# A change to a kernel

A Trainium2 kernel in Tile. Each change is traced through the code before it is run; then its result is given, and at the end why.

## The inputs

The reference program's inputs, by name, type and shape:

~~~text
x: float32 [8, 64, 512]
ctx_1024: float32 [8, 1601, 256]
L0_xattn_Wq: float32 [512, 2048]
L0_xattn_Wk: float32 [256, 2048]
L0_xattn_Wv: float32 [256, 2048]
L0_xattn_Wo: float32 [2048, 512]
L0_xattn_gq: float32 [128]
L0_xattn_gk: float32 [128]
L0_attn_w_attn: float32 [512, 1536]
L0_attn_b_attn: float32 [1536]
L0_attn_w_proj: float32 [512, 512]
L0_attn_b_proj: float32 [512]
L0_ffn_w_gate_up: float32 [4096, 512]
L0_ffn_w_proj: float32 [512, 2048]
~~~

## The kernel

This version passes the check below.

~~~python
from contextlib import ExitStack
import concourse.bass as bass
import concourse.tile as tile
from concourse import bass_utils, mybir
from concourse.bass import ts
from concourse.masks import make_identity
from concourse._compat import with_exitstack
F32 = mybir.dt.float32
BF = mybir.dt.bfloat16
FR = mybir.dt.float32r
AF = mybir.ActivationFunctionType
ALU = mybir.AluOpType
AX = mybir.AxisListType
PSUM = bass.MemoryType.PSUM
DRAM = bass.MemoryType.DRAM
P = 128
NEG = -1.0e30
SCALE_MIN = 1.0011717677116394e-08
EPS = 1.0e-5
EPS_F32 = 1.1920928955078125e-07
@with_exitstack
def perceiver_kernel(
    ctx: ExitStack,
    tc: tile.TileContext,
    x: bass.AP,
    cx: bass.AP,
    wq: bass.AP,
    wk: bass.AP,
    wv: bass.AP,
    wo: bass.AP,
    gq: bass.AP,
    gk: bass.AP,
    w_attn: bass.AP,
    b_attn: bass.AP,
    w_aproj: bass.AP,
    b_aproj: bass.AP,
    w_gu: bass.AP,
    w_fproj: bass.AP,
    out: bass.AP,
):
    nc = tc.nc
    B, S, D = x.shape
    KV, C = cx.shape[1:]
    INNER = wq.shape[1]
    HD = gq.shape[0]
    H = INNER // HD
    G = 2
    HG = H // G
    NT = B * S
    NTT = NT // P
    ND = D // P
    NC = C // P
    NJ = (KV + P - 1) // P
    TAIL = KV - (NJ - 1) * P
    FF = w_fproj.shape[1]
    NF = FF // P
    AH = 16
    AD = D // AH
    W = HG * S
    def rows(j):
        return TAIL if j == NJ - 1 else P
    xf = x.rearrange("b s d -> (b s) d")
    outf = out.rearrange("b s d -> (b s) d")
    nc.scalar.preload_act_table_set("natural_log_exp_and_others")
    const = ctx.enter_context(tc.tile_pool(name="const", bufs=1))
    small = ctx.enter_context(tc.tile_pool(name="small", bufs=4))
    big = ctx.enter_context(tc.tile_pool(name="big", bufs=4))
    wkv = ctx.enter_context(tc.tile_pool(name="wkv", bufs=2))
    dram = ctx.enter_context(tc.tile_pool(name="dram", bufs=1, space=DRAM))
    ident = const.tile([P, P], F32, name="ident")
    make_identity(nc, ident)
    identb = const.tile([P, P], BF, name="identb")
    nc.vector.tensor_copy(identb, ident)
    ones = const.tile([P, 1], F32, name="ones")
    nc.vector.memset(ones, 1.0)
    ones_r = const.tile([P, P], FR, name="ones_r")
    nc.vector.tensor_copy(ones_r, ones.to_broadcast([P, P]))
    eps_t = const.tile([P, 1], F32, name="eps_t")
    nc.vector.memset(eps_t, EPS)
    eps32_t = const.tile([P, 1], F32, name="eps32_t")
    nc.vector.memset(eps32_t, EPS_F32)
    zero_t = const.tile([P, 1], F32, name="zero_t")
    nc.vector.memset(zero_t, 0.0)
    fw = dram.tile([3 * NF, P, 4, P], BF, name="fw")
    def rsqrt_into(dst, src, scale, eps_tile):
        n = dst.shape[0]
        nc.scalar.activation(dst, src, AF.Ln, bias=eps_tile[:n], scale=scale)
        nc.scalar.activation(dst, dst, AF.Exp, bias=zero_t[:n], scale=-0.5)
    def sum_rows(out_, parts):
        for i, part in enumerate(parts):
            nc.tensor.matmul(
                out_, ones_r, part, start=(i == 0), stop=(i == len(parts) - 1)
            )
    def normalise(src, t, work):
        st = small.tile([P, 6], F32, tag="st", name="st")
        nc.vector.bn_stats(st, src[:, t, :])
        mv = small.tile([P, 2], F32, tag="mv", name="mv")
        nc.vector.bn_aggr(mv, st)
        rstd = small.tile([P, 1], F32, tag="rstd", name="rstd")
        rsqrt_into(rstd, mv[:, 1:2], 1.0, eps_t)
        xn = work.tile([P, D], F32, tag="xn", name="xn", bufs=2)
        nc.vector.tensor_scalar(
            xn, src[:, t, :], mv[:, 0:1], rstd, ALU.subtract, ALU.mult
        )
        return xn
    def split(hi, lo, src):
        nc.scalar.copy(hi, src)
        nc.vector.tensor_tensor(lo, src, hi.bitcast(F32), ALU.subtract)
    wk_sb = [wkv.tile([P, NC, HG * HD], F32, tag="w", name=f"wk{g}") for g in range(G)]
    a_sb = [
        [big.tile([P, HG, NT], F32, tag="A", name=f"a{g}{c}") for c in range(NC)]
        for g in range(G)
    ]
    xs = ctx.enter_context(ExitStack())
    ctxp = xs.enter_context(tc.tile_pool(name="ctxp", bufs=1, side="right"))
    cxn, cxT = {}, {}
    def load_context(b, j):
        r = rows(j)
        t = ctxp.tile([P, C], F32, tag="cxn", name="cxn", bufs=16)
        nc.sync.dma_start(t[:r, :], cx[b, j * P : j * P + r, :])
        cxn[b, j] = t
    NB = 4 * NC
    NJF = NJ - 1
    cxB = {}
    def load_blocks(b, q):
        t = ctxp.tile([P, NC, 16, 32], F32, tag="cxB", name="cxB", bufs=2)
        src = cx[b, 4 * q * P : 4 * (q + 1) * P, :].rearrange(
            "(ki kj) (c ci cj) -> ci kj c ki cj", kj=32, c=NC, cj=32
        )
        for i in range(4):
            nc.sync.dma_start(t[32 * i : 32 * i + 32], src[i])
        cxB[b, q] = t
    cxP = const.tile([P, NC, B, TAIL], F32, name="cxP")
    krP = const.tile([P, B, H], F32, name="krP")
    def load_tails(qp):
        t = qp.tile([P, B, C], F32, tag="wq3", name="cxt")
        nc.sync.dma_start(
            t[:TAIL], cx[:, NJF * P :, :].rearrange("b k c -> k b c")
        )
        return t
    def key_roots(ct, g, kr, new_kp, new_ksq):
        r = kr.shape[0]
        ssq = small.tile([P, HG], F32, tag="ssq", name="ssq")
        for p in range(HG // 4):
            kp = new_kp()
            for c in range(NC):
                nc.tensor.matmul(
                    kp[:r].rearrange("p h d -> p (h d)"),
                    ct(c),
                    wk_sb[g][:, c, ts(p, 4 * HD)],
                    start=(c == 0),
                    stop=(c == NC - 1),
                )
            ksq = new_ksq()
            nc.scalar.activation(ksq[:r], kp[:r], AF.Square)
            nc.vector.tensor_reduce(ssq[:r, ts(p, 4)], ksq[:r], AX.X, ALU.add)
        rsqrt_into(kr, ssq[:r], 1.0 / HD, eps_t)
    def tail_roots(i, g, new_kp, new_ksq):
        flat = cxP.rearrange("p c b k -> p c (b k)")
        n0, n1 = i * P, min((i + 1) * P, B * TAIL)
        kr = small.tile([P, HG], F32, tag="krt", name="krt")[: n1 - n0]
        key_roots(lambda c: flat[:, c, n0:n1], g, kr, new_kp, new_ksq)
        for b in range(B):
            a, e = max(n0, b * TAIL), min(n1, (b + 1) * TAIL)
            if a < e:
                nc.sync.dma_start(
                    krP[a - b * TAIL : e - b * TAIL, b, ts(g, HG)], kr[a - n0 : e - n0, :]
                )
    n_tails = (B * TAIL + P - 1) // P
    with tc.tile_pool(name="qphase", bufs=1) as qp, tc.tile_pool(
        name="qps", bufs=2, space=PSUM
    ) as ps:
        cxt = load_tails(qp)
        def load_wk(g, p):
            cols = slice(4 * HD * p, 4 * HD * (p + 1))
            nc.sync.dma_start(
                wk_sb[g][:, :, cols],
                wk[:, g * HG * HD : (g + 1) * HG * HD][:, cols].rearrange(
                    "(c p) n -> p c n", p=P
                ),
            )
        for p in range(HG // 4):
            load_wk(0, p)
        x_sb = qp.tile([P, NTT, D], F32, name="x_sb")
        for t in range(NTT):
            nc.sync.dma_start(x_sb[:, t, :], xf[ts(t, P), :])
        gq_t = const.tile([P, 1], F32, name="gq_t")
        gk_t = const.tile([P, 1], F32, name="gk_t")
        nc.scalar.dma_start(gq_t, gq.rearrange("(p o) -> p o", o=1))
        nc.scalar.dma_start(gk_t, gk.rearrange("(p o) -> p o", o=1))
        wq_sb = []
        def load_wq(i):
            t = qp.tile([P, ND, 4 * HD], F32, tag=f"wq{i}", name=f"wq{i}")
            nc.sync.dma_start(
                t, wq[:, ts(i, 4 * HD)].rearrange("(c p) n -> p c n", p=P)
            )
            wq_sb.append(t)
        load_wq(0)
        load_wq(1)
        for p in range(HG // 4):
            load_wk(1, p)
        load_wq(2)
        load_blocks(0, 0)
        xT = qp.tile([P, ND, NT], F32, name="xT_q")
        gqk = const.tile([P, 1], F32, name="gqk")
        nc.vector.scalar_tensor_tensor(
            gqk, gq_t, float(HD) ** -0.5, gk_t, ALU.mult, ALU.mult
        )
        wkT, qraw, qr = {}, {}, {}
        def transpose_wk(h):
            g, hg = divmod(h, HG)
            tp = ps.tile([P, NC, P], F32, tag="tp", name="tp_wk")
            for c in range(NC):
                nc.tensor.transpose(tp[:, c, :], wk_sb[g][:, c, ts(hg, HD)], ident)
            wkT[h] = qp.tile([P, NC, P], F32, tag="wkT", name="wkT", bufs=3)
            nc.scalar.activation(wkT[h], tp, AF.Copy, scale=gqk)
        def queries(h):
            qps = ps.tile([P, NT], F32, tag="q", name="qps")
            for c in range(ND):
                nc.tensor.matmul(
                    qps,
                    wq_sb[h // 4][:, c, ts(h % 4, HD)],
                    xT[:, c, :],
                    start=(c == 0),
                    stop=(c == ND - 1),
                )
            qraw[h] = qp.tile([P, NT], F32, tag="qraw", name="qraw", bufs=3)
            nc.vector.tensor_copy(qraw[h], qps)
            qsq = qp.tile([P, NT], F32, tag="qsq", name="qsq", bufs=2)
            nc.scalar.activation(qsq, qraw[h], AF.Square)
            qr[h] = [
                qp.tile([P, NT], FR, tag=n_, name=n_, bufs=2) for n_ in ("qhi", "qlo")
            ]
            split(*qr[h], qsq)
        def query_roots(h):
            qss = ps.tile([P, NT], F32, tag="ss", name="qss", bufs=1)
            sum_rows(qss, qr[h])
            qr[h] = qp.tile([P, NT], F32, tag="qr", name="qr", bufs=2)
            rsqrt_into(qr[h], qss, 1.0 / HD, eps_t)
        def score_weights(h):
            g, hg = divmod(h, HG)
            for c in range(NC):
                aps = ps.tile([P, NT], F32, tag="a", name="aps")
                nc.tensor.matmul(aps, wkT[h][:, c, :], qraw[h], start=True, stop=True)
                nc.vector.tensor_tensor(a_sb[g][c][:, hg, :], aps, qr[h], ALU.mult)
            for kept in (wkT, qraw, qr):
                kept.pop(h)
        with tc.manual_schedule(engines={mybir.EngineType.PE}):
            for b in range(B):
                tp = ps.tile([P, NC, P], F32, tag="tp", name="tp_cx")
                for c in range(NC):
                    nc.tensor.transpose(
                        tp[:, c, :TAIL], cxt[:TAIL, b, ts(c, P)], ident[:TAIL, :TAIL]
                    )
                (nc.scalar.copy if b % 2 else nc.vector.tensor_copy)(
                    cxP[:, :, b, :], tp[:, :, :TAIL]
                )
            load_wq(3)
            for i in range(n_tails):
                tail_roots(
                    i,
                    0,
                    lambda: ps.tile([P, 4, HD], F32, tag="a", name="kp"),
                    lambda: qp.tile([P, 4, HD], F32, tag="ksq", name="ksq", bufs=2),
                )
                if i > 0:
                    t = i - 1
                    xn = normalise(x_sb, t, qp)
                    tp = ps.tile([P, ND, P], F32, tag="tp", name="tp_ln")
                    for c in range(ND):
                        nc.tensor.transpose(tp[:, c, :], xn[:, ts(c, P)], ident)
                    nc.scalar.copy(xT[:, :, ts(t, P)], tp)
            transpose_wk(0)
            for h in range(H + 1):
                if h < H:
                    queries(h)
                if h + 1 < H:
                    transpose_wk(h + 1)
                if h > 0:
                    query_roots(h - 1)
                    score_weights(h - 1)
    ps = ctx.enter_context(
        tc.tile_pool(name="ps", bufs=2, space=PSUM, reuse_waits="tile")
    )
    work = ctx.enter_context(tc.tile_pool(name="work", bufs=2))
    fq = xs.enter_context(tc.tile_pool(name="fq", bufs=1, side="right"))
    quantised = {}
    def quantise(u):
        if u < 2 * NF:
            src = w_gu[ts(u, P), :]
        else:
            hb, dt = divmod(u - 2 * NF, ND)
            src = w_fproj[ts(dt, P), ts(hb, 512)]
        wf = fq.tile([P, 512], F32, tag="wf", name="wf", bufs=2)
        nc.sync.dma_start(wf, src)
        aw = fq.tile([P, 8, 64], BF, tag="aw", name="aw")
        nc.scalar.activation(aw.rearrange("p g k -> p (g k)"), wf, AF.Abs)
        sg = fq.tile([P, 8, 64], BF, tag="sg", name="sg")
        nc.scalar.activation(sg.rearrange("p g k -> p (g k)"), wf, AF.Sign)
        tot = small.tile([P, 8], F32, tag="tot", name="tot")
        nc.vector.tensor_reduce(tot, aw, AX.X, ALU.add)
        scl = small.tile([P, 8], BF, tag="scl", name="scl")
        nc.vector.tensor_scalar(scl, tot, 1.0 / 64, SCALE_MIN, ALU.mult, ALU.max)
        thr = small.tile([P, 8], F32, tag="thr", name="thr")
        nc.vector.tensor_scalar(thr, scl, 257.0 / 512, None, ALU.mult)
        m = fq.tile([P, 8, 64], BF, tag="m", name="m")
        nc.vector.tensor_tensor(
            m, aw, thr.unsqueeze(2).to_broadcast([P, 8, 64]), ALU.is_gt
        )
        nd = fq.tile([P, 8, 64], BF, tag="nd", name="nd")
        nc.vector.tensor_tensor(
            nd, aw, scl.unsqueeze(2).to_broadcast([P, 8, 64]), ALU.subtract
        )
        nc.gpsimd.tensor_tensor(nd, aw, nd, ALU.subtract)
        nc.gpsimd.tensor_tensor(m, m, sg, ALU.mult)
        nc.gpsimd.tensor_tensor(m, nd, m, ALU.mult)
        quantised[u] = m
    def put_by(u):
        rf = quantised.pop(u).rearrange("p g k -> p (g k)")
        tp = ps.tile([P, 4, P], BF, tag="m", name="tp_fw")
        for c in range(4):
            nc.tensor.transpose(tp[:, c, :], rf[:, ts(c, P)], identb)
        wT = fq.tile([P, 4, P], BF, tag="wT", name="wT")
        nc.scalar.copy(wT, tp)
        nc.sync.dma_start(fw[u], wT)
    def transpose_context(b, j):
        q, k = divmod(j, 4)
        if (b, q) not in cxB:
            load_blocks(b, q)
        t = ctxp.tile([P, NC, P], F32, tag="cxT", name="cxT", bufs=14)
        for c in range(NC):
            nc.vector.transpose(
                t[:, c, :],
                cxB[b, q][:, c, 4 * k : 4 * k + 4].rearrange("p k j -> p (k j)"),
            )
        cxT[b, j] = t
    NU = B * G
    s_sb, mx, mB, den, rB, yps = {}, {}, {}, {}, {}, {}
    def new_kp():
        return ps.tile([P, 4, HD], F32, tag="k", name="kp")
    def new_ksq():
        return work.tile([P, 4, HD], F32, tag="t2", name="ksq", bufs=12)
    def keys_and_scores(u, j):
        b, g = divmod(u, G)
        r = rows(j)
        if j < NJF:
            ct = cxT[b, j]
            kr = small.tile([P, HG], F32, tag="kr", name="kr")
            key_roots(lambda c: ct[:, c, :], g, kr, new_kp, new_ksq)
        else:
            ct = cxP[:, :, b, :]
            kr = krP[:, b, ts(g, HG)]
        sp = ps.tile([P, HG, S], F32, tag="s", name="sp")
        for c in range(NC):
            nc.tensor.matmul(
                sp[:r],
                ct[:, c, :r],
                a_sb[g][c][:, :, ts(b, S)],
                start=(c == 0),
                stop=(c == NC - 1),
            )
        s = work.tile([P, HG, S], F32, tag="s", name="s", bufs=16)
        nc.vector.tensor_tensor(
            s[:r], sp[:r], kr[:r].unsqueeze(2).to_broadcast([r, HG, S]), ALU.mult
        )
        s_sb[u, j] = s
        if j == 1:
            mx[u] = work.tile([P, HG, S], F32, tag="t2", name="mx", bufs=12)
            nc.vector.tensor_tensor(mx[u], s_sb[u, 0], s, ALU.max)
        elif j > 1:
            nc.vector.tensor_tensor(mx[u][:r], mx[u][:r], s[:r], ALU.max)
    def spread_diag(col):
        hi = small.tile([P, W // P], FR, tag="chi", name="chi", bufs=2)
        nc.vector.tensor_copy(hi, col)
        lo = small.tile([P, W // P], FR, tag="clo", name="clo", bufs=2)
        nc.vector.tensor_tensor(lo, col, hi.bitcast(F32), ALU.subtract)
        dg = []
        for part in (hi, lo):
            d = work.tile([P, W // P, P], FR, tag="t2", name="dg", bufs=12)
            nc.vector.tensor_tensor(
                d,
                ident.unsqueeze(1).to_broadcast([P, W // P, P]),
                part.bitcast(F32).unsqueeze(2).to_broadcast([P, W // P, P]),
                ALU.mult,
            )
            dg.append(d.rearrange("p a k -> p (a k)"))
        return dg
    def spread(parts):
        bp = ps.tile([P, W], F32, tag="m", name="bp")
        sum_rows(bp, parts)
        return bp
    def spread_max(u):
        bp = spread(mB[u])
        mB[u] = work.tile([P, HG, S], F32, tag="t2", name="mB", bufs=12)
        nc.scalar.copy(mB[u].rearrange("p h s -> p (h s)"), bp)
    def find_max(u):
        tp = ps.tile([P, W // P, P], F32, tag="m", name="tp_mx")
        flat = mx[u].rearrange("p h s -> p (h s)")
        for i in range(W // P):
            nc.tensor.transpose(tp[:, i, :], flat[:, ts(i, P)], ident)
        m = small.tile([P, W // P], F32, tag="m4", name="m4")
        nc.vector.tensor_reduce(m, tp, AX.X, ALU.max)
        mB[u] = spread_diag(m)
    def probabilities(u, j):
        r = rows(j)
        s = s_sb[u, j]
        nc.vector.tensor_tensor(s[:r], s[:r], mB[u][:r], ALU.subtract)
        nc.scalar.activation(s[:r], s[:r], AF.Exp, bias=zero_t[:r], scale=1.0)
        if j == 1:
            den[u] = work.tile([P, HG, S], F32, tag="t2", name="den", bufs=12)
            nc.vector.tensor_tensor(den[u], s_sb[u, 0], s, ALU.add)
        elif j > 1:
            nc.vector.tensor_tensor(den[u][:r], den[u][:r], s[:r], ALU.add)
    def weigh_context(u, j):
        b, g = divmod(u, G)
        r = rows(j)
        if j == 0:
            yps[u] = [
                ps.tile([P, HG, S], F32, tag=f"y{c}", name=f"y{c}", bufs=1)
                for c in range(NC)
            ]
        s = s_sb.pop((u, j))
        for c in range(NC):
            nc.tensor.matmul(
                yps[u][c],
                cxn[b, j][:r, ts(c, P)],
                s[:r],
                start=(j == 0),
                stop=(j == NJ - 1),
            )
    def find_sum(u):
        rB[u] = [
            work.tile([P, W], FR, tag="t2", name=f"den{n_}", bufs=12) for n_ in "hl"
        ]
        split(*rB[u], den[u].rearrange("p h s -> p (h s)"))
    def spread_sum(u):
        bp = spread(rB[u])
        rB[u] = work.tile([P, HG, S], F32, tag="t2", name="rB", bufs=12)
        nc.vector.reciprocal(rB[u].rearrange("p h s -> p (h s)"), bp)
    def finish(u):
        b, g = divmod(u, G)
        for c in range(NC):
            nc.vector.tensor_tensor(
                a_sb[g][c][:, :, ts(b, S)], yps[u][c], rB[u], ALU.mult
            )
    AHEAD = 2
    LAG = 2
    NQ = 3 * NF
    tiles = [(b, j) for b in range(B) for j in range(NJ)]
    full = [(b, j) for b, j in tiles if j < NJF]
    tails = [(i, g) for i in range(n_tails) for g in range(1, G)]
    n_tp, n_q = 0, 0
    o_sb, wo_sb = {}, {}
    last = NU - 1
    def load_wv(g):
        t = wkv.tile([P, NC, HG * HD], F32, tag="w", name=f"wv{g}")
        nc.sync.dma_start(
            t, wv[:, ts(g, HG * HD)].rearrange("(c p) n -> p c n", p=P)
        )
        return t
    def load_wo(h):
        wo_sb[h] = work.tile([P, D], F32, tag="s", name="wo", bufs=16)
        nc.sync.dma_start(wo_sb[h], wo[ts(h, HD), :])
    def values(h, tag):
        g, hg = divmod(h, HG)
        vp = ps.tile([P, NT], F32, tag=tag, name="vp")
        for c in range(NC):
            nc.tensor.matmul(
                vp,
                wv_sb[g][:, c, ts(hg, HD)],
                a_sb[g][c][:, hg, :],
                start=(c == 0),
                stop=(c == NC - 1),
            )
        if g == 0:
            o_sb[h] = work.tile([P, NT], F32, tag="og", name="o_h", bufs=HG)
        else:
            o_sb[h] = work.tile([P, NT], F32, tag="t2", name="o_h", bufs=12)
        (nc.scalar.copy if h % 2 else nc.vector.tensor_copy)(o_sb[h], vp)
    def project(op, t, heads):
        for h in heads:
            nc.tensor.matmul(
                op,
                o_sb[h][:, ts(t, P)],
                wo_sb[h],
                start=(h == 0),
                stop=(h == H - 1),
            )
    with tc.manual_schedule(engines={mybir.EngineType.PE}):
        for n in range(NU * NJ):
            u, j = divmod(n, NJ)
            b, g = divmod(u, G)
            if g == 0:
                want = min(b * NJF + j + 1 + AHEAD, len(full))
                while n_tp < want:
                    transpose_context(*full[n_tp])
                    n_tp += 1
            if j > 0 and g == 0:
                load_context(b, j - 1)
                if j == NJF:
                    load_context(b, j)
            keys_and_scores(u, j)
            if 0 < n <= len(tails):
                tail_roots(*tails[n - 1], new_kp, new_ksq)
            if u > 0 and j == 1:
                spread_max(u - 1)
            if u > 0 and j > 0:
                for jp in range(2 * j - 2, min(2 * j, NJ)):
                    probabilities(u - 1, jp)
            uw, jw = divmod(n - NJ - LAG, NJ)
            if uw >= 0:
                weigh_context(uw, jw)
                if jw == NJ - 1:
                    finish(uw)
            if u > 0 and j == 0:
                find_max(u - 1)
            if u > 0 and j == 10:
                find_sum(u - 1)
            if u > 0 and j == 11:
                spread_sum(u - 1)
            if n % 4 == 1 and n_q > 0 and n_q - 1 in quantised:
                put_by(n_q - 1)
            if n % 4 == 2 and n_q < NQ:
                quantise(n_q)
                n_q += 1
            if n == last * NJ + 1:
                wv_sb = [load_wv(0)]
        wv_sb.append(load_wv(1))
        for jw in range(NJ - LAG, NJ):
            weigh_context(last - 1, jw)
        find_max(last)
        finish(last - 1)
        for h in range(HG // 2):
            values(h, "k")
        spread_max(last)
        for h in range(HG // 2, HG):
            values(h, "k")
        x_sb = wkv.tile([P, NTT, D], F32, tag="w", name="x_again")
        nc.sync.dma_start(x_sb, xf.rearrange("(t p) d -> p t d", p=P))
        for j in range(NJ):
            probabilities(last, j)
        n_wo = 0
        for j in range(NJ):
            weigh_context(last, j)
            if j == NJ - 3:
                find_sum(last)
            if j == NJ - 2:
                spread_sum(last)
        for h in range(H):
            load_wo(h)
        wa_qk = big.tile([P, ND, 2 * D], F32, tag="A", name="wa_qk")
        nc.sync.dma_start(
            wa_qk, w_attn[:, 0 : 2 * D].rearrange("(c p) n -> p c n", p=P)
        )
        wa_vp = big.tile([P, 2, ND, D], F32, tag="A", name="wa_vp")
        nc.sync.dma_start(
            wa_vp[:, 0], w_attn[:, 2 * D :].rearrange("(c p) n -> p c n", p=P)
        )
        nc.sync.dma_start(wa_vp[:, 1], w_aproj.rearrange("(c p) n -> p c n", p=P))
        finish(last)
        x1 = x_sb
        ops = {0: ps.tile([P, D], F32, tag="s", name="op")}
        project(ops[0], 0, range(HG))
        for h in range(HG, H):
            values(h, "k")
    xs.close()
    ws = ctx.enter_context(ExitStack())
    blkp = ws.enter_context(
        tc.tile_pool(name="blk", bufs=4, side="right", reuse_waits="tile")
    )
    aw_ = ws.enter_context(
        tc.tile_pool(name="awork", bufs=2, side="right", reuse_waits="tile")
    )
    def blk(shape, name, dtype=F32):
        return blkp.tile(shape, dtype, tag="blk", name=name)
    def t2(shape, name):
        return work.tile(shape, F32, tag="t2", name=name, bufs=12)
    ba = small.tile([P, 2 * ND], F32, tag="ba", name="ba", bufs=1)
    nc.sync.dma_start(ba, b_attn[0 : 2 * D].rearrange("(j p) -> p j", p=P))
    bv = t2([P, D], "bv")
    nc.sync.dma_start(bv, b_attn[2 * D :].partition_broadcast(P))
    bp = t2([P, D], "bp")
    nc.sync.dma_start(bp, b_aproj.partition_broadcast(P))
    mask = t2([P, P], "mask")
    nc.gpsimd.memset(mask, 0.0)
    nc.gpsimd.affine_select(
        out=mask,
        in_=mask,
        pattern=[[-1, P]],
        compare_op=ALU.is_ge,
        fill=NEG,
        base=0,
        channel_multiplier=1,
    )
    nc.gpsimd.memset(mask[S:P, 0:S], NEG)
    wap = wa_vp[:, 1]
    xT_a = blk([P, ND, NT], "xT_a")
    qk = [blk([P, ND, NT], n_) for n_ in ("qa", "ka")]
    v_sb = blk([P, NTT, D], "v_sb")
    x2 = wkv.tile([P, NTT, D], F32, tag="w", name="x2")
    xns, fgu_sb = {}, {}
    def load_fgu(k):
        t = big.tile([P, 8, 4, P], FR, tag="A", name=f"fgu{k}")
        nc.gpsimd.dma_start(
            t.rearrange("p r c h -> p r (c h)"),
            fw[8 * k : 8 * k + 8].rearrange("r p c h -> p r (c h)"),
        )
        fgu_sb[k] = t
    def out_projection(t, heads):
        if heads[0] == 0:
            if t < 2:
                ops[t] = ps.tile([P, D], F32, tag="s", name="op")
            else:
                ops[t] = ps.tile([P, D], F32, tag="y1", name="op", bufs=1)
        project(ops[t], t, heads)
        if heads[-1] == H - 1:
            nc.vector.tensor_tensor(x1[:, t, :], ops.pop(t), x_sb[:, t, :], ALU.add)
            xns[t] = normalise(x1, t, aw_)
    def turn(t, hi, lo=None):
        xn = xns.pop(t)
        tp = ps.tile([P, ND, P], F32, tag="m", name="tp_ln")
        for c in range(ND):
            nc.tensor.transpose(tp[:, c, :], xn[:, ts(c, P)], ident)
        if lo is None:
            nc.scalar.copy(hi[:, :, ts(t, P)], tp)
        else:
            nc.scalar.copy(hi[:, :, ts(t, P)], tp)
            for c in range(ND):
                nc.vector.tensor_tensor(
                    lo[c][:, ts(t, P)],
                    tp[:, c, :],
                    hi[:, c, ts(t, P)].bitcast(F32),
                    ALU.subtract,
                )
    def queries_and_keys(i, j0, cols):
        n = cols.stop - cols.start
        mm = ps.tile([P, NT], F32, tag="s", name="mm_qk")[:, : 2 * n].rearrange(
            "p (j n) -> p j n", j=2
        )
        for j in range(2):
            for c in range(ND):
                nc.tensor.matmul(
                    mm[:, j, :],
                    wa_qk[:, c, ts(ND * i + j0 + j, P)],
                    xT_a[:, c, cols],
                    start=(c == 0),
                    stop=(c == ND - 1),
                )
        bias = ba[:, ND * i + j0 : ND * i + j0 + 2]
        nc.vector.tensor_tensor(
            qk[i][:, j0 : j0 + 2, cols],
            mm,
            bias.unsqueeze(2).to_broadcast([P, 2, n]),
            ALU.add,
        )
    def own_values(t):
        mm = ps.tile([P, D], F32, tag="s", name="mm_v")
        for c in range(ND):
            nc.tensor.matmul(
                mm,
                xT_a[:, c, ts(t, P)],
                wa_vp[:, 0, c, :],
                start=(c == 0),
                stop=(c == ND - 1),
            )
        nc.vector.tensor_tensor(v_sb[:, t, :], mm, bv, ALU.add)
    probs, oTp = {}, {}
    def own_scores(t, rp):
        rs = (2 * rp, 2 * rp + 1)
        sp = {r: ps.tile([P, ND, P], F32, tag="k", name="spa") for r in rs}
        for j in range(ND):
            for r in rs:
                nc.tensor.matmul(
                    sp[r][:, j, :],
                    qk[0][r * AD : (r + 1) * AD, j, ts(t, P)],
                    qk[1][r * AD : (r + 1) * AD, j, ts(t, P)],
                    start=True,
                    stop=True,
                )
        for r in rs:
            if t < NTT - 1:
                e = aw_.tile([P, ND, P], F32, tag="e", name="e", bufs=3)
            else:
                e = t2([P, ND, P], "e")
            nc.vector.scalar_tensor_tensor(
                e,
                sp[r],
                float(AD) ** -0.5,
                mask.unsqueeze(1).to_broadcast([P, ND, P]),
                ALU.mult,
                ALU.add,
            )
            m4 = small.tile([P, ND], F32, tag="m4", name="m4a")
            nc.vector.tensor_reduce(m4, e, AX.X, ALU.max)
            nc.vector.tensor_scalar(m4, m4, -1.0, None, ALU.mult)
            d4 = small.tile([P, ND], F32, tag="d4", name="d4")
            for j in range(ND):
                nc.scalar.activation(
                    e[:, j, :],
                    e[:, j, :],
                    AF.Exp,
                    bias=m4[:, j : j + 1],
                    scale=1.0,
                    accum_out=d4[:, j : j + 1],
                )
            nc.vector.reciprocal(d4, d4)
            nc.vector.tensor_tensor(
                e, e, d4.unsqueeze(2).to_broadcast([P, ND, P]), ALU.mult
            )
            probs[t, r] = e
    def own_weighted(t, rp):
        rs = (2 * rp, 2 * rp + 1)
        eT = {}
        for r in rs:
            e = probs.pop((t, r))
            tp = ps.tile([P, ND, P], F32, tag="m", name="tp_e")
            for j in range(ND):
                nc.tensor.transpose(tp[:, j, :], e[:, j, :], ident)
            eT[r] = aw_.tile([P, ND, P], F32, tag="eT", name="eT")
            nc.scalar.copy(eT[r], tp)
        yield
        if rp == 0:
            oTp[t] = ps.tile([P, ND, P], F32, tag="y0", name="oTp", bufs=1)
        for j in range(ND):
            for r in rs:
                h = 4 * j + r
                nc.tensor.matmul(
                    oTp[t][r * AD : (r + 1) * AD, j, :],
                    v_sb[:, t, ts(h, AD)],
                    eT[r][:, j, :],
                    start=True,
                    stop=True,
                )
    def own_projection(t):
        oT = aw_.tile([P, ND, P], F32, tag="oT", name="oT", bufs=1)
        nc.scalar.copy(oT, oTp.pop(t))
        yield
        mm = ps.tile([P, D], F32, tag="s", name="mm_p")
        for c in range(ND):
            nc.tensor.matmul(
                mm, oT[:, c, :], wap[:, c, :], start=(c == 0), stop=(c == ND - 1)
            )
        nc.gpsimd.tensor_tensor(x1[:, t, :], x1[:, t, :], bp, ALU.add)
        nc.vector.tensor_tensor(x2[:, t, :], mm, x1[:, t, :], ALU.add)
    with tc.manual_schedule(engines={mybir.EngineType.PE}):
        todo = []
        def put(us, f, *args, name=None):
            todo.append((us, f, args, name))
        def fill(us):
            while us > 0 and todo:
                cost, f, args, _ = todo.pop(0)
                f(*args)
                us -= cost
        def need(name):
            while any(x[3] == name for x in todo):
                fill(1e-6)
        def run(gen, us):
            for _ in gen:
                fill(us)
        PAIRS = [range(h, h + 2) for h in range(0, H, 2)]
        for h in PAIRS[HG // 2 :]:
            out_projection(0, h)
        for h in PAIRS:
            out_projection(1, h)
        for h in PAIRS[: HG // 2]:
            out_projection(2, h)
        turn(0, xT_a)
        turn(1, xT_a)
        for j in range(0, ND, 2):
            for i in range(2):
                queries_and_keys(i, j, slice(0, 2 * P))
        own_values(0)
        load_fgu(0)
        load_fgu(NF // 8)
        for h in PAIRS[HG // 2 :]:
            put(1.7, out_projection, 2, h)
        put(3.4, own_values, 1, name="v1")
        put(0.5, turn, 2, xT_a)
        for h in PAIRS[: HG // 2]:
            put(1.7, out_projection, 3, h)
        for j in range(0, ND, 2):
            for i in range(2):
                put(1.8, queries_and_keys, i, j, slice(2 * P, 3 * P))
        todo[-1] = todo[-1][:3] + ("qk2",)
        for h in PAIRS[HG // 2 :]:
            put(1.7, out_projection, 3, h)
        put(3.4, own_values, 2, name="v2")
        put(0.5, turn, 3, xT_a)
        for j in range(0, ND, 2):
            for i in range(2):
                put(1.8, queries_and_keys, i, j, slice(3 * P, 4 * P))
        todo[-1] = todo[-1][:3] + ("qk3",)
        put(0.0, load_fgu, 1)
        put(3.4, own_values, 3, name="v3")
        def split_turn(t):
            xns[t] = normalise(x2, t, aw_)
            turn(t, xT_f, xT_lo)
        pieces = [divmod(i, 2) for i in range(2 * NTT)]
        def scores_of(i):
            if i < len(pieces):
                if pieces[i][0] > 1:
                    need(f"qk{pieces[i][0]}")
                own_scores(*pieces[i])
        scores_of(0)
        for i, (t, rp) in enumerate(pieces[:-2]):
            fill(2.0)
            scores_of(i + 1)
            fill(1.5)
            if t:
                need(f"v{t}")
            run(own_weighted(t, rp), 1.5)
            if i == len(pieces) - 3:
                scores_of(i + 2)
            if rp == 1:
                run(own_projection(t), 1.5)
        need("v3")
        xT_f = blk([P, ND, NT], "xT_f", FR)
        xT_lo = [
            work.tile([P, NT], FR, tag="s", name="xT_lo", bufs=16) for _ in range(ND)
        ]
        xs_ = [xT_f[:, c, :] for c in range(ND)], xT_lo
        load_fgu(NF // 8 + 1)
        for t in range(NTT - 2):
            put(0.5, split_turn, t)
        t = NTT - 1
        run(own_weighted(t, 0), 0.5)
        fill(1e9)
        run(own_weighted(t, 1), 0.5)
        split_turn(t - 1)
        run(own_projection(t), 0.5)
        def gate_or_up(gu, i, r, cols):
            rr = r + i * NF
            for c in range(ND):
                for n_ in range(2):
                    nc.tensor.matmul(
                        gu[:, cols],
                        fgu_sb[rr // 8][:, rr % 8, c, :],
                        xs_[n_][c][:, cols],
                        start=(c == 0 and n_ == 0),
                        stop=(c == ND - 1 and n_ == 1),
                    )
        gu0 = [ps.tile([P, NT], F32, tag=n_, name="gu") for n_ in ("k", "s")]
        for i in range(2):
            gate_or_up(gu0[i], i, 0, slice(0, t * P))
        split_turn(t)
        for i in range(2):
            gate_or_up(gu0[i], i, 0, slice(t * P, NT))
        room = [work.tile([P, NT], FR, tag="s", name="hT", bufs=16) for _ in range(12)]
        room += [work.tile([P, NT], FR, tag="og", name="hT", bufs=HG) for _ in range(HG)]
        for _ in range(3):
            k4 = blk([P, 4, NT], "hT4", FR)
            room += [k4[:, k, :] for k in range(4)]
        hT = [(room[2 * r], room[2 * r + 1]) for r in range(NF)]
        fp_sb = []
        def load_fp(k):
            t = big.tile([P, 8, ND, P], FR, tag="A", name=f"fp{k}")
            u = 2 * NF + 8 * k
            nc.gpsimd.dma_start(
                t.rearrange("p r c h -> p r (c h)"),
                fw[u : u + 8].rearrange("r p c h -> p r (c h)"),
            )
            fp_sb.append(t)
        acc = aw_.tile([P, NT], F32, tag="oT", name="acc", bufs=1)
        for r in range(NF):
            gu = gu0
            if r:
                gu = [ps.tile([P, NT], F32, tag=n_, name="gu") for n_ in ("k", "s")]
                for i in range(2):
                    gate_or_up(gu[i], i, r, slice(0, NT))
            gt = aw_.tile([P, NT], F32, tag="e", name="gt", bufs=3)
            nc.scalar.activation(gt, gu[0], AF.Silu)
            hr = aw_.tile([P, NT], F32, tag="eT", name="hr")
            nc.vector.tensor_tensor(hr, gu[1], gt, ALU.mult)
            split(*hT[r], hr)
            if r == 0:
                nc.scalar.activation(acc, hr, AF.Square)
            else:
                sq = t2([P, NT], "sq")
                nc.scalar.activation(sq, hr, AF.Square)
                nc.gpsimd.tensor_tensor(acc, acc, sq, ALU.add)
            if r == NF // 2 - 1:
                for k in range(NF // 8):
                    load_fp(k)
        for t in range(NTT):
            op = ps.tile([P, D], F32, tag="m", name="fop")
            for r in range(NF):
                w_r = fp_sb[r // 8][:, r // 4 % 2 * 4 : r // 4 % 2 * 4 + 4, r % 4, :]
                for n_ in range(2):
                    nc.tensor.matmul(
                        op,
                        hT[r][n_][:, ts(t, P)],
                        w_r,
                        start=(r == 0 and n_ == 0),
                        stop=(r == NF - 1 and n_ == 1),
                    )
            if t == 0:
                ss = ps.tile([P, NTT], F32, tag="y0", name="ss", bufs=1)
                for k in range(NTT):
                    nc.tensor.matmul(
                        ss[:, k : k + 1], acc[:, ts(k, P)], ones, start=True, stop=True
                    )
                inv = small.tile([P, NTT], F32, tag="inv", name="inv")
                rsqrt_into(inv, ss, 1.0 / FF, eps32_t)
            y = t2([P, D], "fy")
            nc.vector.scalar_tensor_tensor(
                y, op, inv[:, t : t + 1], x2[:, t, :], ALU.mult, ALU.add
            )
            nc.sync.dma_start(outf[ts(t, P), :], y)
_INS = [
    "x",
    "ctx_1024",
    "L0_xattn_Wq",
    "L0_xattn_Wk",
    "L0_xattn_Wv",
    "L0_xattn_Wo",
    "L0_xattn_gq",
    "L0_xattn_gk",
    "L0_attn_w_attn",
    "L0_attn_b_attn",
    "L0_attn_w_proj",
    "L0_attn_b_proj",
    "L0_ffn_w_gate_up",
    "L0_ffn_w_proj",
]
_OUTS = [((8, 64, 512), "float32")]
def kernel(**inputs):
    import numpy as _np
    import concourse.bacc as _bacc
    import concourse.tile as _tile
    from concourse import mybir as _mybir
    from concourse.bass_utils import run_bass_kernel_spmd as _run
    nc = _bacc.Bacc("TRN2", target_bir_lowering=False, num_devices=1)
    arrays, args = {}, []
    for name in _INS:
        a = _np.ascontiguousarray(inputs[name])
        arrays[f"in_{name}_dram"] = a
        args.append(nc.dram_tensor(f"in_{name}_dram", a.shape, _mybir.dt.from_np(a.dtype), kind="ExternalInput").ap())
    for i, (shape, dtype) in enumerate(_OUTS):
        dt = _mybir.dt.from_np(_np.dtype(dtype))
        args.append(nc.dram_tensor(f"out_{i}_dram", shape, dt, kind="ExternalOutput").ap())
    with _tile.TileContext(nc) as tc:
        perceiver_kernel(tc, *args)
    r = _run(nc, [arrays], core_ids=[0])
    got = tuple(r.results[0][f"out_{i}_dram"] for i in range(len(_OUTS)))
    return got[0]
~~~

## The check

Each version is built for the chip and then run in the instruction-level simulator with its race detector on. The run must end, and the outputs must be finite and agree with the reference within bounds. A version can fail by a data race, a semaphore race, a deadlock, NaN or inf, wrong values, a read of memory that it has not written, or a refusal by the build. The simulator fills memory that was never written with NaN and refuses most reads of bytes that still belong to an earlier tile. Tile gives a tile its slot at its first write; tiles of one tag take their slots in the order in which the code first writes them, while other ready work may be reordered; a deadlock over slots is found when the kernel is built. The race detector takes semaphore waits and drains, with what follows from them, as order. Queue order serves between TensorE's matmuls and transposes, except in the row-tile case below; on another engine it does not order a compute instruction's write after an earlier compute instruction's read, whatever the distance. It also counts as data races, when nothing orders them, two engines on one PSUM bank and 32-partition quadrant, reads included; two matmuls from different row tiles of one tiling mode into one bank and quadrant; and two Pool instructions in which different Q7 cores both read or both write the same 16 partitions, the cores being counted from each operand's start partition. A wait on an engine's compute instruction covers its earlier compute instructions. Most reads of SBUF or PSUM bytes last written under another tensor's name are refused, padding included.

## Change 1, to the kernel above

~~~diff
--- before.py
+++ after.py
@@ -113,18 +113,19 @@
     ]
     xs = ctx.enter_context(ExitStack())
     ctxp = xs.enter_context(tc.tile_pool(name="ctxp", bufs=1, side="right"))
+    CXN = 6
     cxn, cxT = {}, {}
-    def load_context(b, j):
-        r = rows(j)
-        t = ctxp.tile([P, C], F32, tag="cxn", name="cxn", bufs=16)
+    def load_context(u, j):
+        b, r = u // G, rows(j)
+        t = ctxp.tile([P, C], F32, tag="cxn", name="cxn", bufs=CXN)
         nc.sync.dma_start(t[:r, :], cx[b, j * P : j * P + r, :])
-        cxn[b, j] = t
+        cxn[u, j] = t
     NB = 4 * NC
     NJF = NJ - 1
     cxB = {}
     def load_blocks(b, q):
-        t = ctxp.tile([P, NC, 16, 32], F32, tag="cxB", name="cxB", bufs=2)
-        src = cx[b, 4 * q * P : 4 * (q + 1) * P, :].rearrange(
+        t = ctxp.tile([P, NC, 8, 32], F32, tag="cxB", name="cxB", bufs=3)
+        src = cx[b, 2 * q * P : 2 * (q + 1) * P, :].rearrange(
             "(ki kj) (c ci cj) -> ci kj c ki cj", kj=32, c=NC, cj=32
         )
         for i in range(4):
@@ -200,7 +201,8 @@
         for p in range(HG // 4):
             load_wk(1, p)
         load_wq(2)
-        load_blocks(0, 0)
+        for q in range(3):
+            load_blocks(0, q)
         xT = qp.tile([P, ND, NT], F32, name="xT_q")
         gqk = const.tile([P, 1], F32, name="gqk")
         nc.vector.scalar_tensor_tensor(
@@ -323,42 +325,65 @@
         wT = fq.tile([P, 4, P], BF, tag="wT", name="wT")
         nc.scalar.copy(wT, tp)
         nc.sync.dma_start(fw[u], wT)
-    def transpose_context(b, j):
-        q, k = divmod(j, 4)
-        if (b, q) not in cxB:
-            load_blocks(b, q)
-        t = ctxp.tile([P, NC, P], F32, tag="cxT", name="cxT", bufs=14)
-        for c in range(NC):
-            nc.vector.transpose(
-                t[:, c, :],
-                cxB[b, q][:, c, 4 * k : 4 * k + 4].rearrange("p k j -> p (k j)"),
-            )
-        cxT[b, j] = t
+    cxS = {}
+    def transpose_context(b, q):
+        for k in range(q, min(q + 2, NJF // 2)):
+            if (b, k) not in cxB:
+                load_blocks(b, k)
+        t = ctxp.tile([P, NC, 2 * P], F32, tag="cxT", name="cxT", bufs=7)
+        nc.vector.transpose(
+            t.rearrange("p c k -> p (c k)"),
+            cxB[b, q].rearrange("p c k j -> p (c k j)"),
+        )
+        cxT[b, q] = t
+        (a11, a12), (a21, a22) = [
+            [t[:, c, ts(i, P)] for c in range(NC)] for i in range(2)
+        ]
+        sums = work.tile([P, 4, P], F32, tag="og", name="cxS", bufs=HG)
+        s1, s2, s3, s4 = [sums[:, i, :] for i in range(4)]
+        eng = nc.gpsimd if (b, q) != (0, 0) else nc.vector
+        eng.tensor_tensor(s1, a21, a22, ALU.add)
+        eng.tensor_tensor(s3, a11, a21, ALU.subtract)
+        eng.tensor_tensor(s2, s1, a11, ALU.subtract)
+        eng.tensor_tensor(s4, a12, s2, ALU.subtract)
+        cxS[b, q] = s1, s2, s3, s4
+    wkS = {}
+    def weight_sums(g, eng):
+        (b11, b12), (b21, b22) = [
+            [wk_sb[g][:, c, ts(i, 4 * HD)] for i in range(2)] for c in range(NC)
+        ]
+        t = fq.tile([P, 3, 4 * HD], F32, name=f"wkS{g}")
+        t1, t2_, n4 = [t[:, i, :] for i in range(3)]
+        eng.tensor_tensor(t1, b12, b11, ALU.subtract)
+        eng.tensor_tensor(t2_, b22, t1, ALU.subtract)
+        eng.tensor_tensor(b12, b22, b12, ALU.subtract)
+        eng.tensor_tensor(n4, b21, t2_, ALU.subtract)
+        wkS[g] = b11, b21, b22, t1, t2_, b12, n4
     NU = B * G
     s_sb, mx, mB, den, rB, yps = {}, {}, {}, {}, {}, {}
     def new_kp():
         return ps.tile([P, 4, HD], F32, tag="k", name="kp")
     def new_ksq():
         return work.tile([P, 4, HD], F32, tag="t2", name="ksq", bufs=12)
-    def keys_and_scores(u, j):
+    def scores(u, j):
         b, g = divmod(u, G)
         r = rows(j)
-        if j < NJF:
-            ct = cxT[b, j]
-            kr = small.tile([P, HG], F32, tag="kr", name="kr")
-            key_roots(lambda c: ct[:, c, :], g, kr, new_kp, new_ksq)
-        else:
-            ct = cxP[:, :, b, :]
-            kr = krP[:, b, ts(g, HG)]
         sp = ps.tile([P, HG, S], F32, tag="s", name="sp")
         for c in range(NC):
+            if j < NJF:
+                ct = cxT[b, j // 2][:, c, ts(j % 2, P)]
+            else:
+                ct = cxP[:, c, b, :]
             nc.tensor.matmul(
                 sp[:r],
-                ct[:, c, :r],
+                ct,
                 a_sb[g][c][:, :, ts(b, S)],
                 start=(c == 0),
                 stop=(c == NC - 1),
             )
+        return sp
+    def scale_scores(u, j, sp, kr):
+        r = rows(j)
         s = work.tile([P, HG, S], F32, tag="s", name="s", bufs=16)
         nc.vector.tensor_tensor(
             s[:r], sp[:r], kr[:r].unsqueeze(2).to_broadcast([r, HG, S]), ALU.mult
@@ -369,6 +394,71 @@
             nc.vector.tensor_tensor(mx[u], s_sb[u, 0], s, ALU.max)
         elif j > 1:
             nc.vector.tensor_tensor(mx[u][:r], mx[u][:r], s[:r], ALU.max)
+    def pair_of_tiles(u, q, between):
+        b, g = divmod(u, G)
+        (a11, a12), (_, a22) = [
+            [cxT[b, q][:, c, ts(i, P)] for c in range(NC)] for i in range(2)
+        ]
+        s1, s2, s3, s4 = cxS[b, q]
+        b11, b21, b22, t1, t2_, t3, n4 = wkS[g]
+        ssq = small.tile([P, 2, HG], F32, tag="ssq2", name="ssq2")
+        def bank(tag, name):
+            return ps.tile([P, 4 * HD], F32, tag=tag, name=name)
+        def kept(name):
+            return work.tile([P, 4 * HD], F32, tag="t2", name=name, bufs=12)
+        def product(out_, a, w, start):
+            nc.tensor.matmul(
+                out_, a, w, start=start, stop=True, skip_group_check=not start
+            )
+        def squares(i, half, k):
+            for h in range(4):
+                nc.scalar.activation(
+                    k[:, ts(h, HD)],
+                    k[:, ts(h, HD)],
+                    AF.Square,
+                    accum_out=ssq[:, i, 4 * half + h : 4 * half + h + 1],
+                )
+        p_u = bank("k", "p_u")
+        product(p_u, a11, b11, True)
+        p1 = kept("p1")
+        nc.scalar.copy(p1, p_u)
+        between(0)
+        product(p_u, s2, t2_, False)
+        u2 = kept("u2")
+        nc.scalar.copy(u2, p_u)
+        p_5 = bank("k", "p_5")
+        product(p_5, s1, t1, True)
+        p5 = kept("p5")
+        nc.scalar.copy(p5, p_5)
+        between(1)
+        product(p_u, s3, t3, False)
+        c22 = kept("c22")
+        nc.vector.tensor_tensor(c22, p_u, p5, ALU.add)
+        p_2 = bank("m", "p_2")
+        product(p_2, a12, b21, True)
+        c11 = kept("c11")
+        nc.vector.tensor_tensor(c11, p_2, p1, ALU.add)
+        squares(0, 0, c11)
+        sp = [scores(u, 2 * q)]
+        product(p_u, a22, n4, False)
+        squares(1, 0, p_u)
+        squares(1, 1, c22)
+        product(p_5, s4, b22, False)
+        c12 = kept("c12")
+        nc.vector.tensor_tensor(c12, p_5, u2, ALU.add)
+        squares(0, 1, c12)
+        between(2)
+        sp.append(scores(u, 2 * q + 1))
+        kr = ssq.rearrange("p i h -> p (i h)")
+        rsqrt_into(kr, kr, 1.0 / HD, eps_t)
+        for i in range(2):
+            scale_scores(u, 2 * q + i, sp[i], ssq[:, i, :])
+    def load_contexts(k):
+        nonlocal n_cx
+        while n_cx < min(k, NU * NJ):
+            u, j = divmod(n_cx, NJ)
+            load_context(u, j)
+            n_cx += 1
     def spread_diag(col):
         hi = small.tile([P, W // P], FR, tag="chi", name="chi", bufs=2)
         nc.vector.tensor_copy(hi, col)
@@ -423,7 +513,7 @@
         for c in range(NC):
             nc.tensor.matmul(
                 yps[u][c],
-                cxn[b, j][:r, ts(c, P)],
+                cxn[u, j][:r, ts(c, P)],
                 s[:r],
                 start=(j == 0),
                 stop=(j == NJ - 1),
@@ -443,13 +533,12 @@
             nc.vector.tensor_tensor(
                 a_sb[g][c][:, :, ts(b, S)], yps[u][c], rB[u], ALU.mult
             )
-    AHEAD = 2
     LAG = 2
     NQ = 3 * NF
     tiles = [(b, j) for b in range(B) for j in range(NJ)]
-    full = [(b, j) for b, j in tiles if j < NJF]
+    pairs = [(b, q) for b in range(B) for q in range(NJF // 2)]
     tails = [(i, g) for i in range(n_tails) for g in range(1, G)]
-    n_tp, n_q = 0, 0
+    n_tp, n_q, n_cx = 0, 0, 0
     o_sb, wo_sb = {}, {}
     last = NU - 1
     def load_wv(g):
@@ -487,46 +576,59 @@
                 stop=(h == H - 1),
             )
     with tc.manual_schedule(engines={mybir.EngineType.PE}):
-        for n in range(NU * NJ):
+        weight_sums(0, nc.vector)
+        for n in [u * NJ + 2 * q for u in range(NU) for q in range(NJF // 2 + 1)]:
             u, j = divmod(n, NJ)
             b, g = divmod(u, G)
+            q = j // 2
             if g == 0:
-                want = min(b * NJF + j + 1 + AHEAD, len(full))
+                want = min(b * (NJF // 2) + q + 2, len(pairs))
                 while n_tp < want:
-                    transpose_context(*full[n_tp])
+                    transpose_context(*pairs[n_tp])
                     n_tp += 1
-            if j > 0 and g == 0:
-                load_context(b, j - 1)
-                if j == NJF:
-                    load_context(b, j)
-            keys_and_scores(u, j)
-            if 0 < n <= len(tails):
-                tail_roots(*tails[n - 1], new_kp, new_ksq)
-            if u > 0 and j == 1:
-                spread_max(u - 1)
-            if u > 0 and j > 0:
-                for jp in range(2 * j - 2, min(2 * j, NJ)):
+            load_contexts(n - NJ - LAG + CXN)
+            def weigh(k):
+                uw, jw = divmod(k - NJ - LAG, NJ)
+                if uw >= 0:
+                    weigh_context(uw, jw)
+                    if jw == NJ - 1:
+                        finish(uw)
+            if j == NJF:
+                weigh(n)
+                scale_scores(u, j, scores(u, j), krP[:, b, ts(g, HG)])
+                if n == NJF:
+                    weight_sums(1, nc.gpsimd)
+                continue
+            def between(i):
+                if i < 2:
+                    weigh(n + i)
+                if i == 1:
+                    if u > 0 and q == 0:
+                        find_max(u - 1)
+                    if u > 0 and q == 5:
+                        spread_sum(u - 1)
+                if i == 2:
+                    if u > 0 and q == 0:
+                        spread_max(u - 1)
+                    if q % 2 == 1 and n_q - 1 in quantised:
+                        put_by(n_q - 1)
+            if u > 0 and q == 5:
+                find_sum(u - 1)
+            pair_of_tiles(u, q, between)
+            if u > 0 and q < 5:
+                for jp in range(3 * q - (q > 0), min(3 * q + 2, NJ)):
                     probabilities(u - 1, jp)
-            uw, jw = divmod(n - NJ - LAG, NJ)
-            if uw >= 0:
-                weigh_context(uw, jw)
-                if jw == NJ - 1:
-                    finish(uw)
-            if u > 0 and j == 0:
-                find_max(u - 1)
-            if u > 0 and j == 10:
-                find_sum(u - 1)
-            if u > 0 and j == 11:
-                spread_sum(u - 1)
-            if n % 4 == 1 and n_q > 0 and n_q - 1 in quantised:
-                put_by(n_q - 1)
-            if n % 4 == 2 and n_q < NQ:
+            if u == 0:
+                for i in range(2 * q, min(2 * q + 2, len(tails))):
+                    tail_roots(*tails[i], new_kp, new_ksq)
+            if q % 2 == 0 and n_q < NQ:
                 quantise(n_q)
                 n_q += 1
-            if n == last * NJ + 1:
+            if u == last and q == 1:
                 wv_sb = [load_wv(0)]
         wv_sb.append(load_wv(1))
         for jw in range(NJ - LAG, NJ):
+            load_contexts((last - 1) * NJ + jw + CXN)
             weigh_context(last - 1, jw)
         find_max(last)
         finish(last - 1)
@@ -541,6 +643,7 @@
             probabilities(last, j)
         n_wo = 0
         for j in range(NJ):
+            load_contexts(last * NJ + j + CXN)
             weigh_context(last, j)
             if j == NJ - 3:
                 find_sum(last)
~~~

### Trace

1. Hunks in order.
- `load_context`: keyed by `(u, j)`; tag `cxn` goes from 16 to 6 slots.
- `load_blocks`: 256 rows instead of 512; `cxB` becomes three 2 KiB tiles; three are loaded early.
- `transpose_context`: two token tiles per `cxT` (7 slots), one wide VectorE transpose, plus four sums in tag `og`.
- `weight_sums`: new 6 KiB tiles in `fq`; overwrites `b12` inside `wk_sb`.
- `keys_and_scores` is split into `scores` and `scale_scores`.
- `pair_of_tiles`: seven products in PSUM tags `k` and `m`, results in `t2`, new `ssq2`.
- `load_contexts`, `cxn[u, j]`, counters.
- Main loop by pairs, with `between`; loads added to the closing loops.

2. Sizes. The code unpacks NC into two, so C=256. W=HG*S=512 gives HG=8. `room` holds 12+8+12=32=2*NF entries, so NF=16 and NQ=48. All four x tiles are normalised for i=1..4, so n_tails=5 and TAIL is 65..80. The weight of the old `4 * q` blocks and the old j==10, j==11 triggers gives NJ=13, NJF=12. NU=16.

3. Is the algebra right? With S1=a21+a22, S2=S1-a11, S3=a11-a21, S4=a12-S2 and T1=b12-b11, T2=b22-T1, T3=b22-b12, n4=b21-T2, this is Winograd's form. `p_u` holds a11·b11, then +S2·T2 (`u2`), then +S3·T3. `c22` adds S1·T1, which is right. `c11`=a12·b21+`p1`. `p_u` + a22·n4 is C21. `p_5`+S4·b22+`u2` is C12. The `squares` indices (0,0), (1,0), (1,1), (0,1) match. The tuple `b11, b21, b22, t1, t2_, b12, n4` matches its unpacking, with T3 in place of b12.

4. Does the overwrite of b12 spoil a later reader? `transpose_wk` and the g=0 tails read `wk_sb[0]` before `weight_sums(0, ...)`. The g=1 tails read `wk_sb[1]`: q=0 runs 0,1; q=1 runs 2,3; q=2 runs 4. `weight_sums(1, ...)` comes at n=12. Closed by `if n == NJF`, with Tile ordering the write after those reads.

5. Does `start=False` after `stop=True` accumulate? The Trainium skill on PSUM says the last flag has no effect and that a matmul without the first flag adds where bits are set. `product(p_u, a11, b11, True)` writes all 512 columns of its own bank, so every bit is set. ScalarE and VectorE reads leave them alone. In-place Square on `p_u` is an fp32 ScalarE write to PSUM, legal, and follows the last product. `skip_group_check=not start` asks for the reopening to be accepted; its handling is not printed.

6. Banks: m 2, k 2, s 2, y0 1, y1 1, eight in all. `p_u` and `p_5` take both `k` banks, and nothing inside `between` asks for `k`. `p_2` in `m` is drained by `c11`; `find_max`, `spread_sum`, `spread_max` and `put_by` drain theirs too. `sp[0]` and `sp[1]` fill `s` and free at `scale_scores`. No PE instruction waits on a later PE instruction.

7. Transpose layout. in[32i+kj, c, ki, cj] = cx[32ki+kj, 128c+32i+cj]. The blockwise 32×32 transpose gives out[32i+cj, c, 32ki+kj], which is channel by token. The wide form only has 16 blocks per quadrant.

8. `cxn` slots. At n, loads go to index n-10; weighs use n-15 and n-14. For n=26: indices 0..16 are loaded, 11 and 12 weighed, 0..10 already weighed; live 11..16 is six. At n=207, loads reach 197, weigh 192. Then jw=11 loads to 198 and weighs 193. At the end `min(k, NU * NJ)` stops at 208. Every weighed tile has been loaded.

9. Weigh against probabilities. After q=0: 0,1; q=1: 2..4; q=2: 5..7; q=3: 8..10; q=4: 11,12. Weighs: q=1 0,1; q=2 2,3; q=3 4,5; q=4 6,7; q=5 8,9; j=12 10; next unit 11,12, then `finish`. `find_sum` at q=5 follows probability 12. `spread_max` at q=0 `between(2)` precedes probability 0. All in order.

10. `s` slots: n-13..n-1 remain after the two weighs, 13, plus 2 is 15 of 16. `t2` at q=0: rB, old mx, p1, u2, p5, two dg, c22, c11, c12 is at most ten, with several freed before mB and mx. Twelve suffice.

11. Does `cxT` overflow? At g=0, j=12, q=6, `want` is 6b+8: eight tiles for seven slots. The eighth transpose waits for pair (b,0), last read in unit g=1's first pair. Could that block `weight_sums(1, nc.gpsimd)`, which follows the waiting Pool sums in the code? Only PE is in manual order; ready work on Pool and VectorE may go ahead, and the weight sums need no `cxT` slot. The PE products of unit 1 therefore proceed and release the slot. `og` then holds 6+2=8 sums, exactly HG. The `cxB` look-ahead needs at most the two blocks left, of three. No cycle.

12. Do both `wkS` tiles get slots? They have different names and no tag. If the default tag follows the given name, there are two; if it followed the variable `t`, `wkS1` would wait on `wkS0`, read until unit 14, and the build would find a deadlock. The names differ by g, so separate slots are the likelier reading, though the printed lines do not settle it.

13. Space, in bytes, with TAIL=65. const 6176; small 1824 (ssq2 adds 256, kr drops 128). big 65536, wkv 16384, work 73728, ctxp 26624, fq 21504: total 211776. After `xs.close()`, blk 32768 and awork 16384 replace the latter two: 212800. Against about 208 KiB, little remains. It fits, narrowly; the growth is 128 there.

14. Quantise: q=0,2,4 gives 3×16=48=NQ; put at q=1,3,5, the last at u=15, q=5. All `fw` units are written. `load_wv(0)` takes the slot of `wk_sb[0]`, last read in unit 14; `load_wv(1)` follows the loop.

15. Weighing. `ssq2` is fully written: 2×8 columns by sixteen accumulator outputs before `rsqrt_into`. The new operands start at partition 0, and Pool touches SBUF only. No certain fault was found. The riskiest new access is the reopened accumulation in `p_u`, closed by the initial `product(p_u, a11, b11, True)` over the whole bank. Residual doubts are the default tag of `wkS` and the narrow margin. The forecast is a pass.

Verdict before the run: it passes the check (chance of passing: 75 in 100).

### Result

The version passed the check. It also gave the right result on a Trainium2 chip.

## Why change 1 passed

A near version produced NaN or inf:

~~~text
NonfiniteError: fw_87 has 327680 nan elements, 62.5%
~~~

From that version to this one:

~~~diff
--- before.py
+++ after.py
@@ -582,5 +582,4 @@
             b, g = divmod(u, G)
             q = j // 2
-            step = u * (NJF // 2 + 1) + q
             if g == 0:
                 want = min(b * (NJF // 2) + q + 2, len(pairs))
@@ -609,8 +608,9 @@
                     if u > 0 and q == 5:
                         spread_sum(u - 1)
-                    if step % 2 == 1 and step // 2 in quantised:
-                        put_by(step // 2)
-                if i == 2 and u > 0 and q == 0:
-                    spread_max(u - 1)
+                if i == 2:
+                    if u > 0 and q == 0:
+                        spread_max(u - 1)
+                    if q % 2 == 1 and n_q - 1 in quantised:
+                        put_by(n_q - 1)
             if u > 0 and q == 5:
                 find_sum(u - 1)
@@ -622,5 +622,5 @@
                 for i in range(2 * q, min(2 * q + 2, len(tails))):
                     tail_roots(*tails[i], new_kp, new_ksq)
-            if step % 2 == 0 and n_q < NQ:
+            if q % 2 == 0 and n_q < NQ:
                 quantise(n_q)
                 n_q += 1
~~~

The change builds each pair of tiles from shared sums in a reopened accumulation, but its fragile spot is plain counting. The j==NJF step, q=6, leaves by `continue` before `quantise(n_q)`, so a unit has six working steps of seven. This version quantises at q=0, 2, 4 and writes back at q=1, 3, 5 through `if q % 2 == 1 and n_q - 1 in quantised:`. Three units of work per u over 16 values of u give 48 = NQ, each put right after its quantise.

The near version named the unit by `step // 2`, with `step = u * (NJF // 2 + 1) + q`. For u=0, steps 1, 3, 5 put units 0, 1, 2. At step 6 nothing is quantised, yet `step // 2` moves on: step 7 asks for 3 before step 8 makes it, step 9 asks for 4 while only 3 exists, and the index stays ahead from there. The membership test then skips every put silently. Units 3 to 7 of the first eight that `load_fgu(0)` reads stay unwritten: 5/8 = 62.5%, and 5 × 128 × 512 = 327680, the message's figures. The rule is the simulator's: unwritten memory is NaN.

The trace in hindsight. Step 14 decided the case: `q=0,2,4 gives 3×16=48=NQ` and puts at q=1, 3, 5 recount correctly, and the near version fails exactly there. The trace ranked the reopened accumulation in `p_u` as the riskiest access; the run shows that it holds, though the near failure lay in the put index instead. Step 2 inferred NF=16 and NJ=13; the message fits both. Step 12 rested on an unprinted tag rule for `wkS`, and step 5 on the unprinted handling of `skip_group_check`. The pass settles that the check accepts both, and that the allocation fits; step 13's totals recount, but the exact margin is not run.

To carry over. When a producer and a consumer are spread over loop steps and some steps leave by `continue`, list the index that each one uses across the first skipped step. A consumer guarded by a membership test can drop work silently, so count its calls against the buffer's later reads.
